# A change to a kernel

A Trainium2 kernel in raw Bass for eight cores. Each change is traced through the code before it is run; then its result is given, and at the end why.

## The kernel

This version passes the check below.

~~~python
from contextlib import ExitStack
import concourse.bass as bass
from concourse import mybir
P = 128
F32 = mybir.dt.float32
F32R = mybir.dt.float32r
I32 = mybir.dt.int32
U32 = mybir.dt.uint32
ALU = mybir.AluOpType
ACT = mybir.ActivationFunctionType
CORES = 8
N_FEAT = 32
DEPTH = 256
HALVES = DEPTH // P
N_DENSE = 16
TILES = 2
ROWS = TILES * P
LOOKED = (1, 6, 18, 23, 24)
N_LOOK = len(LOOKED)
GATHERED = tuple(f for f in range(N_FEAT) if f not in LOOKED)
F = len(GATHERED)
SLOTS = GATHERED + LOOKED
ROW_TILES = 8
CHUNKS = 2 * N_LOOK
CHUNK_TILES = ROW_TILES // 2
GATHERS = ROWS * F // P
UNITS = GATHERS // 2
UNIT = 2 * P
LAST_UNIT = UNITS - 1
assert UNITS * UNIT == ROWS * F
X_RING = 24
STAGE_RING = 3
PART_RING = 5
ONEHOT_RING = 4
QUAD = P // N_FEAT
Q = P // QUAD
QUADS = TILES * Q
GROUP = 4
BANK_QUADS = 2048 // (4 * N_FEAT)
GROUPS = QUADS // GROUP
TILE_GROUPS = Q // GROUP
K_TILES = 4
B = 8
BLOCKS = ((8, 0), (16, 0), (24, 0), (24, 16))
SQUARES = (8, 24)
EARLY_BLOCKS, LATE_BLOCKS = (1, 2), (0, 3)
T_COLUMNS = (slice(16, 24), slice(24, 32), slice(0, 16))
T_PIECES = len(T_COLUMNS)
WARM_FIRST, WARM_LAST = 28, 8
LOOK_AT = {0: (0, 1), **{q - 1: (q,) for q in range(2, CHUNKS)}}
DOTS_FROM = CHUNKS - 1
QUADS_A_STEP = 5
IDS_AT = 1
def quads_until(step):
    if step < DOTS_FROM:
        return 0
    whole = UNIT * min(step, UNITS) // F // QUAD
    return whole if step >= UNITS else min(whole, QUADS_A_STEP * (step - DOTS_FROM + 1))
def groups_until(step):
    return quads_until(step) // GROUP
FIRST_DONE = next(step for step in range(UNITS) if quads_until(step) >= Q)
STAGES = (None, None, "turn", "layer1a", "layer1b", "layer2", "layer3")
FIRST_TILE_AT = {FIRST_DONE + k: what for k, what in enumerate(STAGES)}
LAYER1_PARTS = {"layer1a": (0, 1), "layer1b": (2, 3)}
def by_dve(u):
    if u <= DOTS_FROM:
        return u in (DOTS_FROM - 2, DOTS_FROM)
    if FIRST_DONE < u <= FIRST_DONE + 2:
        return False
    return u % 2 == 0 and u != LAST_UNIT
def copied_by_dve(u):
    return sum(by_dve(v) or v == LAST_UNIT for v in range(u))
def copied_by_act(u):
    return sum(not by_dve(v) for v in range(u))
def unit_spans(u):
    spans, at = [], 0
    while at < UNIT:
        row, slot = divmod(UNIT * u + at, F)
        left = UNIT - at
        if slot or left < F:
            piece = (at, row, 1, slot, min(F - slot, left))
        else:
            piece = (at, row, left // F, 0, F)
        spans.append(piece)
        at += piece[2] * piece[4]
    return spans
def row_places():
    return [(q // Q, Q * j + q % Q) for q in range(QUADS) for j in range(QUAD)]
def operand_rows():
    def row(a, b):
        i, m = sorted((SLOTS[a], SLOTS[b]))
        return i * (2 * N_FEAT - i - 1) // 2 + (m - i - 1)
    n_pairs = N_FEAT * (N_FEAT - 1) // 2
    rows = []
    for m0, i0 in BLOCKS:
        for m in range(m0, m0 + B):
            for i in range(i0, i0 + 2 * B):
                if m == i:
                    rows.append(n_pairs + B * SQUARES.index(m0) + m - m0)
                elif m0 <= i < m:
                    rows.append(row(i - B, m - B))
                else:
                    rows.append(row(i, m))
    assert sorted(rows) == list(range(n_pairs + N_DENSE))
    return rows
def build(nc, ids, ids_looked, joined, tables, dense, w1, b1, w2, b2, w3, y):
    H1, H2 = w1.shape[2], w2.shape[2]
    M1, M2 = H1 // P, H2 // P
    TABLE_P = tables[0].shape[0]
    TABLE_SPLIT = TABLE_P // 16 * 16
    with ExitStack() as ctx:
        def sb(name, shape, dt=F32):
            return ctx.enter_context(nc.sbuf_tensor(name, shape, dt))
        def ps(name, shape):
            return ctx.enter_context(nc.psum_tensor(name, shape, F32))
        def sem(name):
            return ctx.enter_context(nc.semaphore(name))
        ids_sb = sb("ids_sb", [P, 2, GATHERS], I32)
        rows_sb = sb("rows_sb", [P, GATHERS], U32)
        X = sb("X", [P, X_RING, DEPTH])
        XT = sb("XT", [P, HALVES, ROWS, N_FEAT])
        ids_all = sb("ids_all", [P, N_LOOK, ROWS], I32)
        row_of = sb("row_of", [P, ROW_TILES])
        stage = [sb(f"stage{k}", [P, ROW_TILES, DEPTH]) for k in range(STAGE_RING)]
        def chunk_of(q):
            n, c = divmod(q, 2)
            return stage[n % STAGE_RING][0:TABLE_P, CHUNK_TILES * c:CHUNK_TILES * (c + 1), :]
        part_hi = [sb(f"part_hi{k}", [P, CHUNK_TILES, DEPTH], F32R) for k in range(PART_RING)]
        part_lo = [sb(f"part_lo{k}", [P, CHUNK_TILES, DEPTH], F32R) for k in range(PART_RING)]
        onehot = [sb(f"onehot{k}", [P, CHUNK_TILES, ROWS], F32R) for k in range(ONEHOT_RING)]
        Z = sb("Z", [P, N_FEAT, Q])
        T = sb("T", [P, 2, N_FEAT, N_FEAT // 2])
        TT = sb("TT", [P, K_TILES, P])
        h1 = sb("h1", [P, M1, P])
        h2 = sb("h2", [P, M2, P])
        y_sb = sb("y_sb", [1, TILES, P])
        dense_sb = sb("dense_sb", [P, TILES, N_DENSE])
        w1_sb = sb("w1_sb", [P, K_TILES, H1])
        w2_sb = sb("w2_sb", [P, M1, H2])
        w3_sb = sb("w3_sb", [P, M2])
        b1_sb = sb("b1_sb", [P, M1])
        b2_sb = sb("b2_sb", [P, M2])
        ident = sb("ident", [P, P])
        below = sb("below", [P, B, B])
        xt_ps = [ps(f"xt_ps{k}", [P, HALVES, UNIT]) for k in range(2)]
        dots_ps = [ps(f"dots_ps{k}", [P, BANK_QUADS, N_FEAT]) for k in range(2)]
        def turned_rows(u, h):
            return xt_ps[h][:, 0, :] if u == LAST_UNIT else xt_ps[u % 2][:, h, :]
        banks = [ps(f"bank{k}", [P, 4, P]) for k in range(4)]
        look_ps = [[banks[2 * k + h][:, 0:2, :].rearrange("p a b -> p (a b)") for h in range(HALVES)] for k in range(2)]
        ids_ps = [dots_ps[n // 2 % 2][:, :, :].rearrange("p q m -> p (q m)")[:, n % 2 * ROWS:(n % 2 + 1) * ROWS]
                  for n in range(N_LOOK)]
        turn_banks = [banks[0:3], [xt_ps[0][:, :, :].rearrange("p h (k b) -> p (h k) b", b=P),
                                   dots_ps[0][:, :, :].rearrange("p (k q) m -> p k (q m)", k=4),
                                   xt_ps[1][:, :, :].rearrange("p h (k b) -> p (h k) b", b=P)]]
        TURNED_AT = {EARLY_BLOCKS[0]: (0, 0), EARLY_BLOCKS[1]: (1, 0), LATE_BLOCKS[0]: (2, 0), LATE_BLOCKS[1]: (2, 1)}
        H2_BANK = (0, 1)
        Y_BANK = 2
        WARM_BANK = 3
        ids_landed = sem("ids_landed")
        ids_all_landed = sem("ids_all_landed")
        table_landed = [sem(f"table_landed{n}") for n in range(N_LOOK)]
        dense_landed = sem("dense_landed")
        w1_landed = sem("w1_landed")
        w2_landed = sem("w2_landed")
        small_landed = sem("small_landed")
        gathered = [sem(f"gathered{g}") for g in range(GATHERS)]
        slots_waited = sem("slots_waited")
        rows_ready = sem("rows_ready")
        row_of_ready = sem("row_of_ready")
        ids_f32_ready = sem("ids_f32_ready")
        hi_ready = sem("hi_ready")
        lo_ready = sem("lo_ready")
        onehot_ready = sem("onehot_ready")
        looked_up = sem("looked_up")
        looked_stored = sem("looked_stored")
        ident_zeroed = sem("ident_zeroed")
        ident_ready = sem("ident_ready")
        below_ready = sem("below_ready")
        turned = sem("turned")
        xt_by_dve = sem("xt_by_dve")
        xt_by_act = sem("xt_by_act")
        dots_done = sem("dots_done")
        z_by_dve = sem("z_by_dve")
        z_by_act = sem("z_by_act")
        z_turned = sem("z_turned")
        squares_set = sem("squares_set")
        t_ready = sem("t_ready")
        c_turned = sem("c_turned")
        tt_by_dve = sem("tt_by_dve")
        tt_by_act = sem("tt_by_act")
        h1_summed = sem("h1_summed")
        h1_by_act = sem("h1_by_act")
        h1_by_dve = sem("h1_by_dve")
        h2_summed = sem("h2_summed")
        h2_by_act = sem("h2_by_act")
        h2_by_dve = sem("h2_by_dve")
        y_summed = sem("y_summed")
        y_ready = sem("y_ready")
        y_stored = sem("y_stored")
        block = ctx.enter_context(nc.Block())
        @block.sync
        def _(sp):
            def load_table(n):
                if n >= STAGE_RING:
                    sp.wait_ge(lo_ready, 2 * (n - STAGE_RING + 1))
                for rows in (slice(0, TABLE_SPLIT), slice(TABLE_SPLIT, TABLE_P)):
                    sp.dma_start(stage[n % STAGE_RING][rows, :, :], tables[n][rows, :, :]).then_inc(table_landed[n], 16)
            sp.dma_start(ids_sb[:, :, :], ids).then_inc(ids_landed, 16)
            sp.dma_start(ids_all[:, :, :], ids_looked.broadcast_to([P, N_LOOK, ROWS])).then_inc(ids_all_landed, 16)
            for n in range(N_LOOK):
                load_table(n)
            sp.dma_start(dense_sb[:, :, :], dense).then_inc(dense_landed, 16)
            sp.dma_start(w1_sb[:, :, :], w1).then_inc(w1_landed, 16)
            sp.dma_start(w2_sb[:, :, :], w2).then_inc(w2_landed, 16)
            sp.dma_start(b1_sb[:, :], b1).then_inc(small_landed, 16)
            sp.dma_start(b2_sb[:, :], b2).then_inc(small_landed, 16)
            sp.dma_start(w3_sb[:, :], w3).then_inc(small_landed, 16)
            sp.wait_ge(y_ready, TILES)
            sp.dma_start(y, y_sb[:, :, :].rearrange("o t b -> o (t b)")).then_inc(y_stored, 16)
            sp.wait_ge(y_stored, 16)
        @block.gpsimd
        def _(pool):
            pool.iota(row_of[:, :], pattern=[[1, ROW_TILES]], base=0, channel_multiplier=ROW_TILES,
                      allow_small_or_imprecise_dtypes=True).then_inc(row_of_ready, 1)
            pool.memset(ident[:, :], 0.0).then_inc(ident_zeroed, 1)
            pool.wait_ge(ident_zeroed, 1)
            pool.affine_select(out=ident[:, :], in_=ident[:, :], compare_op=ALU.not_equal, fill=1.0,
                               base=0, pattern=[[-1, P]], channel_multiplier=1).then_inc(ident_ready, 1)
            pool.memset(below[:, :, :], 1.0).then_inc(below_ready, 1)
            pool.wait_ge(below_ready, 1)
            pool.affine_select(out=below[:, :, :], in_=below[:, :, :], compare_op=ALU.is_gt, fill=0.0, base=0,
                               pattern=[[1, B], [-1, B]], channel_multiplier=0).then_inc(below_ready, 1)
            pool.wait_ge(rows_ready, 1)
            for g in range(GATHERS):
                if g >= X_RING and g % 2 == 0:
                    pool.wait_ge(turned, (g - X_RING) // 2 + 1)
                    pool.sem_inc(slots_waited, 1)
                pool.indirect_dma_start(
                    X[:, g % X_RING, :], None, joined, bass.IndirectOffsetOnAxis(rows_sb[:, g:g + 1], 0)
                ).then_inc(gathered[g], 16)
        @block.tensor
        def _(pe):
            def wait_copied(u):
                if copied_by_dve(u):
                    pe.wait_ge(xt_by_dve, copied_by_dve(u))
                if copied_by_act(u):
                    pe.wait_ge(xt_by_act, copied_by_act(u))
            def turn_unit(u):
                if u >= 2:
                    wait_copied(u if u == LAST_UNIT else u - 1)
                for e in range(2):
                    g = 2 * u + e
                    pe.wait_ge(gathered[g], 16)
                    for h in range(HALVES):
                        last = pe.transpose(turned_rows(u, h)[:, e * P:(e + 1) * P], X[:, g % X_RING, h * P:(h + 1) * P],
                                            ident[:, :])
                last.then_inc(turned, 1)
            def keep_warm(turns):
                for _ in range(turns):
                    pe.transpose(banks[WARM_BANK][:, 0, :], ident[:, :], ident[:, :])
            def look_up(q):
                n, c = divmod(q, 2)
                pe.wait_ge(onehot_ready, q + 1)
                for part, ready in ((part_hi, hi_ready), (part_lo, lo_ready)):
                    pe.wait_ge(ready, q + 1)
                    for h in range(HALVES):
                        if c == 0 and n > 1 and part is part_hi:
                            pe.wait_ge(looked_stored, HALVES * (n - 2) + h + 1)
                        for r in range(CHUNK_TILES):
                            last = pe.matmul(look_ps[n % 2][h], part[q % PART_RING][0:TABLE_P, r, h * P:(h + 1) * P],
                                             onehot[q % ONEHOT_RING][0:TABLE_P, r, :],
                                             start=c == 0 and part is part_hi and r == 0,
                                             stop=c == 1 and part is part_lo and r == CHUNK_TILES - 1)
                        if part is part_lo:
                            last.then_inc(looked_up, 1)
            def dots(first, end):
                for q in range(first, end):
                    g, place = divmod(q, GROUP)
                    if q == 0:
                        pe.wait_ge(looked_stored, HALVES * N_LOOK)
                    if g >= 2 and place == 0:
                        pe.wait_ge((z_by_dve, z_by_act)[g % 2], g // 2)
                    for h in range(HALVES):
                        for j in range(QUAD):
                            rows = XT[:, h, QUAD * q + j, :]
                            last = pe.matmul(dots_ps[g % 2][Q * j:Q * (j + 1), place, :], rows, rows,
                                             start=(h == 0), stop=(h == HALVES - 1))
                    if place == GROUP - 1:
                        last.then_inc(dots_done, 1)
            def turn_c(t, blocks):
                if t > 0:
                    pe.wait_ge(y_ready, t)
                for k in blocks:
                    bank, place = TURNED_AT[k]
                    m0, i0 = BLOCKS[k]
                    if k in EARLY_BLOCKS:
                        pe.wait_ge(z_turned, T_PIECES * t + EARLY_BLOCKS.index(k) + 1)
                    else:
                        pe.wait_ge(t_ready, t + 1)
                    pe.transpose(turn_banks[t][bank][:, place, :], T[:, i0 // (2 * B), m0:m0 + B, :].rearrange("p m i -> p (m i)"),
                                 ident[:, :]).then_inc(c_turned, 1)
            def layer1(t, m, blocks):
                for k in blocks:
                    if k in EARLY_BLOCKS:
                        pe.wait_ge(tt_by_act, len(EARLY_BLOCKS) * t + EARLY_BLOCKS.index(k) + 1)
                    else:
                        pe.wait_ge(tt_by_dve, t + 1)
                    last = pe.matmul(banks[m][:, m, :], w1_sb[:, k, m * P:(m + 1) * P], TT[:, k, :],
                                     start=(k == EARLY_BLOCKS[0]), stop=(k == LATE_BLOCKS[-1]))
                if LATE_BLOCKS[-1] in blocks:
                    last.then_inc(h1_summed, 1)
            def layer2(t):
                for k in range(M1):
                    if k == 0:
                        pe.wait_ge(h1_by_dve, M1 // 2 * t + 1)
                    pe.wait_ge((h1_by_act, h1_by_dve)[k % 2], M1 // 2 * t + k // 2 + 1)
                    for m in range(M2):
                        last = pe.matmul(banks[H2_BANK[m]][:, m, :], w2_sb[:, k, m * P:(m + 1) * P], h1[:, k, :],
                                         start=(k == 0), stop=(k == M1 - 1))
                        if k == M1 - 1:
                            last.then_inc(h2_summed, 1)
            def layer3(t):
                for k in range(M2):
                    pe.wait_ge((h2_by_act, h2_by_dve)[k], t + 1)
                    last = pe.matmul(banks[Y_BANK][0:1, 3, :], w3_sb[:, k:k + 1], h2[:, k, :],
                                     start=(k == 0), stop=(k == M2 - 1))
                last.then_inc(y_summed, 1)
            pe.wait_ge(ident_ready, 1)
            keep_warm(WARM_FIRST)
            for step in range(UNITS):
                for q in LOOK_AT.get(step, ()):
                    look_up(q)
                turn_unit(step)
                if quads_until(step) > quads_until(step - 1):
                    wait_copied(step)
                    dots(quads_until(step - 1), quads_until(step))
                what = FIRST_TILE_AT.get(step)
                if what == "turn":
                    turn_c(0, EARLY_BLOCKS + LATE_BLOCKS)
                if what == "layer1a":
                    pe.wait_ge(w1_landed, 16)
                    pe.wait_ge(w2_landed, 16)
                    pe.wait_ge(small_landed, 48)
                for m in LAYER1_PARTS.get(what, ()):
                    layer1(0, m, EARLY_BLOCKS + LATE_BLOCKS)
                if what == "layer2":
                    layer2(0)
                if what == "layer3":
                    layer3(0)
            wait_copied(UNITS)
            dots(quads_until(UNITS - 1), QUADS)
            keep_warm(WARM_LAST)
            turn_c(TILES - 1, EARLY_BLOCKS)
            for k in EARLY_BLOCKS:
                for m in range(M1):
                    layer1(TILES - 1, m, (k,))
                    if k == EARLY_BLOCKS[1] and m == 0:
                        turn_c(TILES - 1, LATE_BLOCKS)
            for m in range(M1):
                layer1(TILES - 1, m, LATE_BLOCKS)
            layer2(TILES - 1)
            layer3(TILES - 1)
        def copy_turned(engine_copy, u):
            for at, row, rows, slot, slots in unit_spans(u):
                done = engine_copy(XT[:, :, row:row + rows, slot:slot + slots],
                                   xt_ps[u % 2][:, :, at:at + rows * slots].rearrange("p h (b f) -> p h b f", f=slots))
            return done
        def copy_last_turned(engine_copy, h):
            for at, row, rows, slot, slots in unit_spans(LAST_UNIT):
                done = engine_copy(XT[:, h, row:row + rows, slot:slot + slots],
                                   turned_rows(LAST_UNIT, h)[:, at:at + rows * slots].rearrange("p (b f) -> p b f", f=slots))
            return done
        def copy_dots(engine_copy, g):
            first = GROUP * g % Q
            return engine_copy(Z[:, :, first:first + GROUP].rearrange("p m q -> p q m"), dots_ps[g % 2][:, 0:GROUP, :])
        @block.vector
        def _(dve):
            def make_lo(q):
                dve.wait_ge(hi_ready, q + 1)
                dve.tensor_tensor(part_lo[q % PART_RING][0:TABLE_P], chunk_of(q),
                                  part_hi[q % PART_RING][0:TABLE_P].bitcast(F32), ALU.subtract).then_inc(lo_ready, 1)
            def make_onehot(q):
                n, c = divmod(q, 2)
                if n % 2 == 0 and c == 0:
                    dve.wait_ge(ids_f32_ready, n // 2 + 1)
                if q >= ONEHOT_RING:
                    dve.wait_ge(looked_up, HALVES * (q - ONEHOT_RING + 1))
                rows = row_of[0:TABLE_P, CHUNK_TILES * c:CHUNK_TILES * (c + 1)].rearrange("p (r o) -> p r o", o=1)
                each = ids_ps[n][0:TABLE_P, :].rearrange("p (o b) -> p o b", o=1)
                shape = [TABLE_P, CHUNK_TILES, ROWS]
                dve.tensor_tensor(onehot[q % ONEHOT_RING][0:TABLE_P, :, :], each.broadcast_to(shape), rows.broadcast_to(shape),
                                  ALU.is_equal).then_inc(onehot_ready, 1)
            def group_dots(g):
                dve.wait_ge(dots_done, g + 1)
                copy_dots(dve.tensor_copy, g).then_inc(z_by_dve, 1)
            def turn_z(t):
                dve.wait_ge(z_by_dve, TILE_GROUPS // 2 * (t + 1))
                dve.wait_ge(z_by_act, TILE_GROUPS // 2 * (t + 1))
                if t > 0:
                    dve.wait_ge(c_turned, K_TILES * t)
                for columns in T_COLUMNS:
                    dve.transpose(T[:, :, columns, :].rearrange("p c m i -> p m c i"), Z[:, columns, :]).then_inc(z_turned, 1)
                if t == 0:
                    dve.wait_ge(below_ready, 2)
                    dve.wait_ge(dense_landed, 16)
                dve.wait_ge(z_turned, T_PIECES * (t + 1))
                def square(m):
                    return T[:, m // (2 * B), m:m + B, m % (2 * B):m % (2 * B) + B]
                for m in SQUARES:
                    done = dve.copy_predicated(square(m), below[:, :, :].bitcast(U32), square(m - B))
                done.then_inc(squares_set, 1)
                dve.wait_ge(squares_set, t + 1)
                for s, m in enumerate(SQUARES):
                    half = T[:, m // (2 * B), :, :].rearrange("p m i -> p (m i)")
                    at = m * 2 * B + m % (2 * B)
                    diagonal = half[:, at:at + (B - 1) * (2 * B + 1) + 1:2 * B + 1]
                    done = dve.tensor_copy(diagonal, dense_sb[:, t, B * s:B * s + B])
                done.then_inc(t_ready, 1)
            def operand(t):
                dve.wait_ge(c_turned, K_TILES * (t + 1))
                dve.tensor_copy(TT[:, 0:K_TILES:3, :], turn_banks[t][2][:, 0:2, :]).then_inc(tt_by_dve, 1)
            def relu1(t, m):
                dve.wait_ge(h1_summed, M1 * t + m + 1)
                dve.tensor_scalar(h1[:, m, :], banks[m][:, m, :], b1_sb[:, m:m + 1], 0.0,
                                  ALU.add, ALU.max).then_inc(h1_by_dve, 1)
            def relu2(t):
                m = 1
                dve.wait_ge(h2_summed, M2 * t + m + 1)
                dve.tensor_scalar(h2[:, m, :], banks[H2_BANK[m]][:, m, :], b2_sb[:, m:m + 1], 0.0,
                                  ALU.add, ALU.max).then_inc(h2_by_dve, 1)
            dve.wait_ge(ids_landed, 16)
            dve.tensor_tensor(rows_sb[:, :], ids_sb[:, 0, :], ids_sb[:, 1, :], ALU.add).then_inc(rows_ready, 1)
            dve.wait_ge(row_of_ready, 1)
            make_onehot(0)
            make_onehot(1)
            make_lo(0)
            make_lo(1)
            for q in range(2, ONEHOT_RING):
                make_onehot(q)
                make_lo(q)
            for step in range(UNITS):
                if by_dve(step):
                    dve.wait_ge(turned, step + 1)
                    copy_turned(dve.tensor_copy, step).then_inc(xt_by_dve, 1)
                if step == LAST_UNIT:
                    dve.wait_ge(turned, step + 1)
                    copy_last_turned(dve.tensor_copy, 0).then_inc(xt_by_dve, 1)
                for q in LOOK_AT.get(step, ()):
                    if q + ONEHOT_RING < CHUNKS:
                        make_onehot(q + ONEHOT_RING)
                        make_lo(q + ONEHOT_RING)
                for g in range(groups_until(step - 1), groups_until(step)):
                    if g % 2 == 0:
                        group_dots(g)
                    if g == TILE_GROUPS - 1:
                        turn_z(0)
                what = FIRST_TILE_AT.get(step)
                if what == "turn":
                    operand(0)
                if what == "layer1a":
                    dve.wait_ge(small_landed, 48)
                for m in LAYER1_PARTS.get(what, ()):
                    if m % 2 == 1:
                        relu1(0, m)
                if what == "layer2":
                    relu2(0)
            for g in range(groups_until(UNITS - 1), GROUPS):
                if g % 2 == 0:
                    group_dots(g)
            turn_z(TILES - 1)
            operand(TILES - 1)
            for m in range(1, M1, 2):
                relu1(TILES - 1, m)
            relu2(TILES - 1)
        @block.scalar
        def _(act):
            def copy(dst, src):
                return act.activation(dst, src, ACT.Copy)
            def convert_ids(n):
                tables_left = min(2, N_LOOK - n)
                if n >= 4:
                    act.wait_ge(onehot_ready, 2 * (n - 2))
                copy(dots_ps[n // 2 % 2][:, :, :].rearrange("p q m -> p (q m)")[:, 0:tables_left * ROWS],
                     ids_all[:, n:n + tables_left, :].rearrange("p n b -> p (n b)")).then_inc(ids_f32_ready, 1)
            def make_hi(q):
                act.wait_ge(table_landed[q // 2], 32)
                if q >= PART_RING:
                    act.wait_ge(looked_up, HALVES * (q - PART_RING + 1))
                copy(part_hi[q % PART_RING][0:TABLE_P], chunk_of(q)).then_inc(hi_ready, 1)
            def store_looked(n):
                for h in range(HALVES):
                    act.wait_ge(looked_up, HALVES * (2 * n + 1) + h + 1)
                    copy(XT[:, h, :, F + n], look_ps[n % 2][h]).then_inc(looked_stored, 1)
            def group_dots(g):
                act.wait_ge(dots_done, g + 1)
                if g == TILE_GROUPS + 1:
                    act.wait_ge(z_turned, T_PIECES)
                copy_dots(copy, g).then_inc(z_by_act, 1)
            def operand(t):
                for e, k in enumerate(EARLY_BLOCKS):
                    act.wait_ge(c_turned, K_TILES * t + e + 1)
                    copy(TT[:, k, :], turn_banks[t][e][:, 0, :]).then_inc(tt_by_act, 1)
            def relu1(t, m):
                act.wait_ge(h1_summed, M1 * t + m + 1)
                act.activation(h1[:, m, :], banks[m][:, m, :], ACT.Relu,
                               bias=b1_sb[:, m:m + 1]).then_inc(h1_by_act, 1)
            def relu2(t):
                m = 0
                act.wait_ge(h2_summed, M2 * t + m + 1)
                act.activation(h2[:, m, :], banks[H2_BANK[m]][:, m, :], ACT.Relu,
                               bias=b2_sb[:, m:m + 1]).then_inc(h2_by_act, 1)
            def out(t):
                act.wait_ge(y_summed, t + 1)
                copy(y_sb[:, t, :], banks[Y_BANK][0:1, 3, :]).then_inc(y_ready, 1)
            act.wait_ge(ids_all_landed, 16)
            convert_ids(0)
            make_hi(0)
            convert_ids(2)
            for q in range(1, ONEHOT_RING):
                make_hi(q)
            for step in range(UNITS):
                for q in LOOK_AT.get(step, ()):
                    if q % 2 == 1:
                        store_looked(q // 2)
                if step == LAST_UNIT:
                    act.wait_ge(turned, step + 1)
                    copy_last_turned(copy, 1).then_inc(xt_by_act, 1)
                elif not by_dve(step):
                    act.wait_ge(turned, step + 1)
                    copy_turned(copy, step).then_inc(xt_by_act, 1)
                if step == IDS_AT:
                    for n in range(4, N_LOOK, 2):
                        convert_ids(n)
                for q in LOOK_AT.get(step, ()):
                    if q + ONEHOT_RING < CHUNKS:
                        make_hi(q + ONEHOT_RING)
                for g in range(groups_until(step - 1), groups_until(step)):
                    if g % 2 == 1:
                        group_dots(g)
                what = FIRST_TILE_AT.get(step)
                if what == "turn":
                    operand(0)
                if what == "layer1a":
                    act.wait_ge(small_landed, 48)
                for m in LAYER1_PARTS.get(what, ()):
                    if m % 2 == 0:
                        relu1(0, m)
                if what == "layer2":
                    relu2(0)
                if what == "layer3":
                    out(0)
            for g in range(groups_until(UNITS - 1), GROUPS):
                if g % 2 == 1:
                    group_dots(g)
            operand(TILES - 1)
            for m in range(0, M1, 2):
                relu1(TILES - 1, m)
            relu2(TILES - 1)
            out(TILES - 1)
def kernel(**inputs):
    import numpy as np
    import concourse.bacc as bacc
    from concourse.bass_utils import run_bass_kernel_spmd
    nc = bacc.Bacc("TRN2", target_bir_lowering=False, num_devices=1)
    per_core = [{} for _ in range(CORES)]
    def given(name, parts):
        parts = [np.ascontiguousarray(a) for a in parts]
        for arrays, a in zip(per_core, parts):
            arrays[name] = a
        return nc.dram_tensor(name, parts[0].shape, mybir.dt.from_np(parts[0].dtype), kind="ExternalInput").ap()
    def same(name, a):
        return given(name, [np.ascontiguousarray(a)] * CORES)
    joined = [np.asarray(inputs[f"tbl_{f}"]) for f in GATHERED]
    before = np.cumsum([0] + [t.shape[0] for t in joined[:-1]]).astype(np.int32)
    def pairs(a):
        return a.reshape(GATHERS, P).T
    ids_in = np.asarray(inputs["ids"])
    assert ids_in.shape[0] == CORES * ROWS
    ids = ids_in[:, list(GATHERED)].reshape(CORES, ROWS, F)
    before = pairs(np.broadcast_to(before, (ROWS, F)))
    ids = given("ids", [np.stack([pairs(ids[c]), before], axis=1) for c in range(CORES)])
    ids_looked = given("ids_looked", list(ids_in[:, list(LOOKED)].reshape(CORES, ROWS, N_LOOK).transpose(0, 2, 1)[:, None]))
    joined = same("joined", np.concatenate(joined, axis=0))
    tables = [np.asarray(inputs[f"tbl_{f}"]) for f in LOOKED]
    tables = [same(f"tbl_{f}", t.reshape(-1, ROW_TILES, DEPTH)) for f, t in zip(LOOKED, tables)]
    tile, lane = np.array(row_places()).T
    dense_in = np.asarray(inputs["dense_ctx"]).reshape(CORES, ROWS, N_DENSE)
    dense = np.empty((CORES, P, TILES, N_DENSE), dense_in.dtype)
    dense[:, lane, tile] = dense_in
    dense = given("dense_ctx", list(dense))
    def by_partition(w):
        return w.reshape(-1, P, w.shape[1]).transpose(1, 0, 2)
    w1 = same("w1", by_partition(np.asarray(inputs["W_top1"])[operand_rows()]))
    b1 = same("b1", np.asarray(inputs["b_top1"]).reshape(-1, P).T)
    w2 = same("w2", by_partition(np.asarray(inputs["W_top2"])))
    b2 = same("b2", np.asarray(inputs["b_top2"]).reshape(-1, P).T)
    w3 = same("w3", np.asarray(inputs["W_top3"]).reshape(-1, P).T)
    y = nc.dram_tensor("y", (1, ROWS), F32, kind="ExternalOutput").ap()
    build(nc, ids, ids_looked, joined, tables, dense, w1, b1, w2, b2, w3, y)
    result = run_bass_kernel_spmd(nc, per_core, core_ids=list(range(CORES)))
    y = np.stack([r["y"][0] for r in result.results])
    return y[:, tile * P + lane].reshape(-1, 1)
~~~

## The check

Each version is built for the chip and then run in the instruction-level simulator with its race detector on. The run must end, and the outputs must be finite and agree with the reference within bounds. A version can fail by a data race, a semaphore race, a deadlock, NaN or inf, wrong values, a read of memory that it has not written, or a refusal by the build. The simulator fills memory that was never written with NaN and refuses most reads of bytes that still belong to an earlier tile.

## Change 1, to the kernel above

~~~diff
--- before.py
+++ after.py
@@ -15,7 +15,7 @@
 N_DENSE = 16
 TILES = 2
 ROWS = TILES * P
-LOOKED = (1, 6, 18, 23, 24)
+LOOKED = (1, 6, 18, 23, 24, 25, 28, 31)
 N_LOOK = len(LOOKED)
 GATHERED = tuple(f for f in range(N_FEAT) if f not in LOOKED)
 F = len(GATHERED)
@@ -29,9 +29,11 @@
 LAST_UNIT = UNITS - 1
 assert UNITS * UNIT == ROWS * F
 X_RING = 24
+PACE = 370
 STAGE_RING = 3
 PART_RING = 5
 ONEHOT_RING = 4
+IDS_FIRST = 2
 QUAD = P // N_FEAT
 Q = P // QUAD
 QUADS = TILES * Q
@@ -47,10 +49,9 @@
 T_COLUMNS = (slice(16, 24), slice(24, 32), slice(0, 16))
 T_PIECES = len(T_COLUMNS)
 WARM_FIRST, WARM_LAST = 28, 8
-LOOK_AT = {0: (0, 1), **{q - 1: (q,) for q in range(2, CHUNKS)}}
-DOTS_FROM = CHUNKS - 1
+LOOK_AT = {n: (2 * n, 2 * n + 1) for n in range(N_LOOK)}
+DOTS_FROM = N_LOOK - 1
 QUADS_A_STEP = 5
-IDS_AT = 1
 def quads_until(step):
     if step < DOTS_FROM:
         return 0
@@ -118,6 +119,7 @@
         ids_sb = sb("ids_sb", [P, 2, GATHERS], I32)
         rows_sb = sb("rows_sb", [P, GATHERS], U32)
         X = sb("X", [P, X_RING, DEPTH])
+        pace = sb("pace", [P, PACE])
         XT = sb("XT", [P, HALVES, ROWS, N_FEAT])
         ids_all = sb("ids_all", [P, N_LOOK, ROWS], I32)
         row_of = sb("row_of", [P, ROW_TILES])
@@ -148,8 +150,6 @@
             return xt_ps[h][:, 0, :] if u == LAST_UNIT else xt_ps[u % 2][:, h, :]
         banks = [ps(f"bank{k}", [P, 4, P]) for k in range(4)]
         look_ps = [[banks[2 * k + h][:, 0:2, :].rearrange("p a b -> p (a b)") for h in range(HALVES)] for k in range(2)]
-        ids_ps = [dots_ps[n // 2 % 2][:, :, :].rearrange("p q m -> p (q m)")[:, n % 2 * ROWS:(n % 2 + 1) * ROWS]
-                  for n in range(N_LOOK)]
         turn_banks = [banks[0:3], [xt_ps[0][:, :, :].rearrange("p h (k b) -> p (h k) b", b=P),
                                    dots_ps[0][:, :, :].rearrange("p (k q) m -> p k (q m)", k=4),
                                    xt_ps[1][:, :, :].rearrange("p h (k b) -> p (h k) b", b=P)]]
@@ -165,10 +165,9 @@
         w2_landed = sem("w2_landed")
         small_landed = sem("small_landed")
         gathered = [sem(f"gathered{g}") for g in range(GATHERS)]
-        slots_waited = sem("slots_waited")
+        paced = sem("paced")
         rows_ready = sem("rows_ready")
         row_of_ready = sem("row_of_ready")
-        ids_f32_ready = sem("ids_f32_ready")
         hi_ready = sem("hi_ready")
         lo_ready = sem("lo_ready")
         onehot_ready = sem("onehot_ready")
@@ -207,8 +206,13 @@
                 for rows in (slice(0, TABLE_SPLIT), slice(TABLE_SPLIT, TABLE_P)):
                     sp.dma_start(stage[n % STAGE_RING][rows, :, :], tables[n][rows, :, :]).then_inc(table_landed[n], 16)
             sp.dma_start(ids_sb[:, :, :], ids).then_inc(ids_landed, 16)
-            sp.dma_start(ids_all[:, :, :], ids_looked.broadcast_to([P, N_LOOK, ROWS])).then_inc(ids_all_landed, 16)
-            for n in range(N_LOOK):
+            def load_ids(n, end):
+                sp.dma_start(ids_all[:, n:end, :],
+                             ids_looked[:, n:end, :].broadcast_to([P, end - n, ROWS])).then_inc(ids_all_landed, 16)
+            load_ids(0, IDS_FIRST)
+            load_table(0)
+            load_ids(IDS_FIRST, N_LOOK)
+            for n in range(1, N_LOOK):
                 load_table(n)
             sp.dma_start(dense_sb[:, :, :], dense).then_inc(dense_landed, 16)
             sp.dma_start(w1_sb[:, :, :], w1).then_inc(w1_landed, 16)
@@ -233,9 +237,11 @@
                                pattern=[[1, B], [-1, B]], channel_multiplier=0).then_inc(below_ready, 1)
             pool.wait_ge(rows_ready, 1)
             for g in range(GATHERS):
-                if g >= X_RING and g % 2 == 0:
-                    pool.wait_ge(turned, (g - X_RING) // 2 + 1)
-                    pool.sem_inc(slots_waited, 1)
+                if g > 0:
+                    if g >= X_RING and g % 2 == 0:
+                        pool.wait_ge(turned, (g - X_RING) // 2 + 1)
+                    pool.memset(pace[:, :], 0.0).then_inc(paced, 1)
+                    pool.wait_ge(paced, g)
                 pool.indirect_dma_start(
                     X[:, g % X_RING, :], None, joined, bass.IndirectOffsetOnAxis(rows_sb[:, g:g + 1], 0)
                 ).then_inc(gathered[g], 16)
@@ -382,12 +388,12 @@
                                   part_hi[q % PART_RING][0:TABLE_P].bitcast(F32), ALU.subtract).then_inc(lo_ready, 1)
             def make_onehot(q):
                 n, c = divmod(q, 2)
-                if n % 2 == 0 and c == 0:
-                    dve.wait_ge(ids_f32_ready, n // 2 + 1)
+                if n == IDS_FIRST and c == 0:
+                    dve.wait_ge(ids_all_landed, 32)
                 if q >= ONEHOT_RING:
                     dve.wait_ge(looked_up, HALVES * (q - ONEHOT_RING + 1))
                 rows = row_of[0:TABLE_P, CHUNK_TILES * c:CHUNK_TILES * (c + 1)].rearrange("p (r o) -> p r o", o=1)
-                each = ids_ps[n][0:TABLE_P, :].rearrange("p (o b) -> p o b", o=1)
+                each = ids_all[0:TABLE_P, n:n + 1, :]
                 shape = [TABLE_P, CHUNK_TILES, ROWS]
                 dve.tensor_tensor(onehot[q % ONEHOT_RING][0:TABLE_P, :, :], each.broadcast_to(shape), rows.broadcast_to(shape),
                                   ALU.is_equal).then_inc(onehot_ready, 1)
@@ -432,6 +438,7 @@
             dve.wait_ge(ids_landed, 16)
             dve.tensor_tensor(rows_sb[:, :], ids_sb[:, 0, :], ids_sb[:, 1, :], ALU.add).then_inc(rows_ready, 1)
             dve.wait_ge(row_of_ready, 1)
+            dve.wait_ge(ids_all_landed, 16)
             make_onehot(0)
             make_onehot(1)
             make_lo(0)
@@ -477,12 +484,6 @@
         def _(act):
             def copy(dst, src):
                 return act.activation(dst, src, ACT.Copy)
-            def convert_ids(n):
-                tables_left = min(2, N_LOOK - n)
-                if n >= 4:
-                    act.wait_ge(onehot_ready, 2 * (n - 2))
-                copy(dots_ps[n // 2 % 2][:, :, :].rearrange("p q m -> p (q m)")[:, 0:tables_left * ROWS],
-                     ids_all[:, n:n + tables_left, :].rearrange("p n b -> p (n b)")).then_inc(ids_f32_ready, 1)
             def make_hi(q):
                 act.wait_ge(table_landed[q // 2], 32)
                 if q >= PART_RING:
@@ -513,11 +514,7 @@
             def out(t):
                 act.wait_ge(y_summed, t + 1)
                 copy(y_sb[:, t, :], banks[Y_BANK][0:1, 3, :]).then_inc(y_ready, 1)
-            act.wait_ge(ids_all_landed, 16)
-            convert_ids(0)
-            make_hi(0)
-            convert_ids(2)
-            for q in range(1, ONEHOT_RING):
+            for q in range(ONEHOT_RING):
                 make_hi(q)
             for step in range(UNITS):
                 for q in LOOK_AT.get(step, ()):
@@ -529,9 +526,6 @@
                 elif not by_dve(step):
                     act.wait_ge(turned, step + 1)
                     copy_turned(copy, step).then_inc(xt_by_act, 1)
-                if step == IDS_AT:
-                    for n in range(4, N_LOOK, 2):
-                        convert_ids(n)
                 for q in LOOK_AT.get(step, ()):
                     if q + ONEHOT_RING < CHUNKS:
                         make_hi(q + ONEHOT_RING)
~~~

### Trace

1. Hunks in order.
 - `LOOKED` grows to 8 features, so `N_LOOK`, `F`, `GATHERS`, `UNITS`, `CHUNKS` and the schedule move.
 - `PACE`, `IDS_FIRST` are new.
 - `LOOK_AT` does one table per step; `DOTS_FROM` changes; `IDS_AT` goes.
 - `pace` is a new SBUF buffer.
 - `ids_ps` (views of `dots_ps`) goes.
 - `slots_waited` and `ids_f32_ready` go; `paced` comes.
 - SP splits the id load into two DMAs, both on `ids_all_landed`.
 - Pool runs a `memset` of `pace` before each gather after the first.
 - `make_onehot` reads `ids_all` directly, with waits of 16 and 32.
 - ACT loses `convert_ids` and its waits.

2. Constants. F = 24; GATHERS = 256*24/128 = 48; UNITS = 24; 24*256 = 6144 = 256*24, so the assertion holds. CHUNKS = 16, DOTS_FROM = 7. `quads_until`: step 7 gives min(18, 5) = 5, step 8 gives 10, step 12 min(32, 30) = 30, step 13 min(34, 35) = 34, step 23 gives 61. FIRST_DONE = 13, so turn is at 15 and layer3 at 19, inside 24 steps. By DVE: units 5, 7, 8, 10, 12, 16, 18, 20, 22, plus half of 23.

3. Space, in bytes per partition, with M1 = 4 and M2 = 2 from `LAYER1_PARTS` and `H2_BANK`. ids_sb 384, rows_sb 192, X 24576, pace 1480, XT 65536, ids_all 8192, row_of 32, stage 24576, parts 40960, onehot 16384, Z 4096, T 4096, TT 2048, h1 2048, h2 1024, y_sb 1024, dense 128, w1 8192, w2 4096, w3 and biases 32, ident 512, below 256. The sum is 209864. The Trainium skill's SBUF page gives 224 KiB less 16 KiB of descriptor scratch, 212992. About 3 KiB remain, so it fits. PSUM still holds eight bank-sized tensors.

4. Table shapes. `TABLE_P = tables[0].shape[0]` is applied to features 25, 28 and 31 too. Their sizes are not in the printed lines, so nothing more can be said.

5. Pool. Does the `pace` memset overlap itself, or lose the slot wait? For g = 1 the memset raises `paced` to 1 and `pool.wait_ge(paced, g)` waits for 1; g = 47 waits for 47. Every memset is thus complete before the next. For g = 24, `wait_ge(turned, 1)` covers unit 0, which read slots 0 and 1; g = 25 follows in program order; g = 46 waits for 12, and unit 11 read slots 22 and 23. `slots_waited` had no waiter, so nothing depended on it. Pool writes only SBUF here, which is legal.

6. Chunks through the rings. First: PE at step 0 runs `look_up(0)` and `look_up(1)`; DVE then makes onehot 4, waiting for `looked_up` 2, the reader of ring slot 0. `make_hi(5)` waits for `looked_up` 2 before reusing part slot 0; `make_lo(5)` waits for `hi_ready` 6 and inherits that. Middle: `load_table(3)` waits for `lo_ready` 2, both chunks of stage 0. Last: `load_table(7)` waits for `lo_ready` 10, and lo(9) is made at DVE step 2. PE step 7 uses chunks 14 and 15, made at step 5.

7. Is there a cycle with ACT's `store_looked`? At step n ACT waits for `looked_up` 4n+4, which PE gives before `turn_unit(n)`, while ACT's `make_hi` for step n+2 comes later in its own step n. PE at step n+2 is the one that needs it, and `turn_unit(n+2)` needs only copies through unit n. PE's `looked_stored` wait for table 7 is 11 and 12, given by table 5. No cycle.

8. Dots. At q = 0 `pe.wait_ge(looked_stored, HALVES * N_LOOK)` is 16, met by ACT at step 7 before anything needing dots. Quads 0 to 4 need rows 0 to 19, elements below 480, hence units 0 and 1; `wait_copied(7)` covers 0 to 6. Group 2 starts at q = 8, step 8, needing `z_by_dve` 1, given by group 0 copied in step 7. Group 3 (q = 12, step 9) needs `z_by_act` 1, given in step 8. Group 6 (q = 24, step 11) needs `z_by_dve` 3; group 4 closed at q = 19, step 10. With `convert_ids` gone, nothing else uses `dots_ps` early, so those removed waits protected only that use.

9. First tile. Group 7 falls at step 13, so `turn_z(0)` waits for four copies from each engine. ACT's group 9 falls at step 15 and waits for `z_turned` 3. `turn_c(0)` at step 15 writes banks 0 to 2, whose lookups were stored before q = 0. The layer waits on `tt_by_act`, `tt_by_dve` and the h1 counters then order bank reuse. The last unit's `wait_copied(23)` covers both xt banks.

10. New operand. `each = ids_all[0:TABLE_P, n:n + 1, :]` is int32 [TABLE_P, 1, 256], broadcast over 4 tiles against fp32 `row_of`. The VectorE page says integer operands are converted, exact below 2^24, and both inputs start at partition 0. Legal as far as that page goes.

11. Who writes `ids_all` before the first read? SP issues `load_ids(0, IDS_FIRST)`, two DMAs of table 0, then `load_ids(IDS_FIRST, N_LOOK)`. Both id DMAs end in `.then_inc(ids_all_landed, 16)`. Between them SP waits for nothing: `load_table(0)` has `n >= STAGE_RING` false. So both are in flight together.

12. What can satisfy `dve.wait_ge(ids_all_landed, 16)`? The count reaches 32 from two groups of 16. The Trainium skill's DMA page says completion is not FIFO per issuing engine, and that with two DMAs in flight on one semaphore a wait for the first 16 can pass on the second's early increments, before the first has landed. The broadcast source sets no order between them. DVE's onehots 0 to 3 read `ids_all[:, 0:2]` right after that wait, so their producer is not pinned.

13. Does another line pin it? `ids_landed` belongs to a different DMA. `hi_ready` is waited on only by `make_lo`, after `make_onehot(0)`, and says that table 0 landed. The second wait, 32, at q = 4 is full and sound, but late. By contrast `table_landed[n]` waits for 32 of 32 and `small_landed` for 48 of 48. The threshold of 16 out of 32 is left open.

14. Weighing. Rings, slots, banks, space and the step schedule close. What remains is the partial wait on `ids_all_landed`, a wait that increments of either id DMA can meet; the unordered read of `ids_all` follows from the same cause. This is present on every schedule, and comes at the start of the DVE stream. The doubt is whether the detector treats two DMAs from one queue as completing in order; the skill's statement is against that. The forecast is a semaphore race.

Verdict before the run: it fails with a semaphore race (chance of passing: 29 in 100).

### Result

The version failed with a semaphore race.

~~~text
SemaphoreRace: DVE (I-1573) waits for semaphore $101 ids_all_landed >= 16, which can be met by SP (I-53) (incremented it to 16) and also by SP (I-56) (incremented it to 32): on hardware the wait may pass after either.
~~~

## Trying a fix

Step 12 found it: I-53 and I-56 are SP's two id loads, raising ids_all_landed to 16 and 32, while DVE's I-1573 accepts 16 from either. The partial wait needs its own semaphore; waiting for 32 at the start would undo the split.

~~~diff
--- before.py
+++ after.py
@@ -160,4 +160,5 @@
         ids_landed = sem("ids_landed")
         ids_all_landed = sem("ids_all_landed")
+        ids_rest_landed = sem("ids_rest_landed")
         table_landed = [sem(f"table_landed{n}") for n in range(N_LOOK)]
         dense_landed = sem("dense_landed")
@@ -207,10 +208,10 @@
                     sp.dma_start(stage[n % STAGE_RING][rows, :, :], tables[n][rows, :, :]).then_inc(table_landed[n], 16)
             sp.dma_start(ids_sb[:, :, :], ids).then_inc(ids_landed, 16)
-            def load_ids(n, end):
+            def load_ids(n, end, landed):
                 sp.dma_start(ids_all[:, n:end, :],
-                             ids_looked[:, n:end, :].broadcast_to([P, end - n, ROWS])).then_inc(ids_all_landed, 16)
-            load_ids(0, IDS_FIRST)
+                             ids_looked[:, n:end, :].broadcast_to([P, end - n, ROWS])).then_inc(landed, 16)
+            load_ids(0, IDS_FIRST, ids_all_landed)
             load_table(0)
-            load_ids(IDS_FIRST, N_LOOK)
+            load_ids(IDS_FIRST, N_LOOK, ids_rest_landed)
             for n in range(1, N_LOOK):
                 load_table(n)
@@ -390,5 +391,5 @@
                 n, c = divmod(q, 2)
                 if n == IDS_FIRST and c == 0:
-                    dve.wait_ge(ids_all_landed, 32)
+                    dve.wait_ge(ids_rest_landed, 16)
                 if q >= ONEHOT_RING:
                     dve.wait_ge(looked_up, HALVES * (q - ONEHOT_RING + 1))
~~~

Each id load now owns a semaphore whose full count is 16, so onehots 0 to 3 wait for the first load and onehot 4 waits for the second before any later table is read. One semaphore is added, yet GATHERS fell from 54 to 48, so the total stays small. SBUF is unchanged. The remaining risk is a hidden second fault, such as the comparison of int32 ids with fp32 rows; the retraced rings and waits close. Chance of passing: 88 in 100.

The patched version passed the check.

The pass confirms that the reported wait is ordered and that no second fault shows in this check; the patched version was not run on a chip. The patch cures the fault: each id load fills its own semaphore, and each DVE wait asks for that load's full 16. It gives up one semaphore and no overlap. `table_landed` and `small_landed` are waited at their full 32 and 48, so the code shows no other place to mend.

## Why change 1 failed

The rule comes from the Trainium skill's DMA page: a DMA's 16 counts come from up to 16 engines that finish separately, so with two DMAs in flight on one semaphore a count of 16 on it does not show that either has landed. Before the change one id DMA filled `ids_all_landed`, and `act.wait_ge(ids_all_landed, 16)` asked for its full count. On a chip, `make_onehot` could read `ids_all[:, 0:2]` before it landed and build wrong one-hot rows (not run).

The trace in hindsight. Steps 11 and 12 decided it. One slip in step 13: "`hi_ready` is waited on only by `make_lo`" is false, since PE's `look_up` also waits on it through `pe.wait_ge(ready, q + 1)`; neither wait protects the reads of `ids_all` in `make_onehot(0)` and `make_onehot(1)`. Step 4 had to leave the table sizes open, as they are not printed. Step 14's doubt, whether the detector takes same-queue DMAs as completing in order, is settled: it does not. The patched version's pass also settles that steps 3 to 10 hid no other failure of this check. The stale read of `ids_all` named in step 14 follows from the same wait; the message does not report it separately.

To carry over. When one DMA is split into two that keep the same semaphore, check every wait below the combined total: while both can be in flight, the first 16 does not identify the first DMA.
